# A change to a kernel

A Trainium2 kernel in Tile. Each change is traced through the code before it is run; then its result is given, and at the end why.

## The inputs

The reference program's inputs, by name, type and shape:

~~~text
x: float32 [3125, 128]
src: int32 [53125]
dst: int32 [53125]
edge_type_8: int32 [53125]
L0_gnn_W1: float32 [8, 128, 128]
L0_gnn_root1: float32 [128, 128]
L0_gnn_b1: float32 [128]
L0_gnn_W2: float32 [8, 128, 128]
L0_gnn_root2: float32 [128, 128]
L0_gnn_b2: float32 [128]
L0_gnn_W3: float32 [8, 128, 128]
L0_gnn_root3: float32 [128, 128]
L0_gnn_b3: float32 [128]
L1_gnn_W1: float32 [128, 128]
L1_gnn_b1: float32 [128]
L1_gnn_W2: float32 [128, 128]
L1_gnn_b2: float32 [128]
L1_gnn_gamma: float32 [128]
L1_gnn_beta: float32 [128]
~~~

## The kernel

This version passes the check below. Parts that the changes do not touch are left out, as marked.

~~~python
from contextlib import ExitStack
import numpy as np
import concourse.bass as bass
import concourse.tile as tile
from concourse import mybir
from concourse._compat import with_exitstack
F32 = mybir.dt.float32
F16 = mybir.dt.float16
BF16 = mybir.dt.bfloat16
F8 = mybir.dt.float8e4
I32 = mybir.dt.int32
AF = mybir.ActivationFunctionType
OP = mybir.AluOpType
AX = mybir.AxisListType
N, D, E, R = 3125, 128, 53125, 8
NT = 25
NP = NT * 128
TR = 104
T = 4 * TR
W = 64
EPS = 1e-5
LAST = E - (T - 1) * 128
EPAD = T * 128
SH, SW, ST, SI, SG = 256.0, 1024.0, 1024.0, 1024.0, 2048.0
SM = ST * SI
SR = SM / SH
D0 = (2304, 2048, 2048)
DLO = min(D0)
CD = 32
DH = 3136
NCH = (DH - DLO) // CD
CW = 288
NC4 = 12 * CW
GS = 4
NGRP = DH // GS
GC = 7
GP = NGRP // GC
NROW = EPAD // 16
INF = float("inf")
SIZE = {F16: 2, BF16: 2, F8: 1}
def window_base(t):
    c = ((t * 128 + 64) * N) // E - W // 2
    return max(0, min(NP - W, c - c % 2))
def blocks_below(d):
    cuts = list(range(0, d - 128, 512)) + [d - 128, d]
    return list(zip(cuts[:-1], cuts[1:]))
def pieces(t, blocks):
    b = window_base(t)
    out = []
    for k, (lo, hi) in enumerate(blocks):
        a, z = max(b, lo), min(b + W, hi)
        if a < z:
            out.append((k, a, z))
    return out
def tiles_below(d):
    return next((t for t in range(T) if window_base(t) >= d), T)
class Event:
    def __init__(self, n=1):
        self.n, self.t = n, 0.0
    def done(self, t):
        self.n -= 1
        self.t = max(self.t, t)
    def at(self):
        return self.t if self.n <= 0 else INF
class Slots:
    def __init__(self, n):
        self.free = [0.0] * n
    def at(self):
        return min(self.free) if self.free else INF
    def take(self):
        self.free.remove(min(self.free))
    def give(self, t):
        self.free.append(t)
class Thread:
    def __init__(self, gen, prio, t):
        self.gen, self.prio, self.t, self.last, self.req, self.wake = gen, prio, t, None, None, 0.0
class Plan:
    HOP, DMA_LAG, DMA_RATE = 80.0, 1900.0, 330.0
    def __init__(self):
        self.clock = dict.fromkeys(("PE", "ACT", "DVE", "POOL", "SP", "HW", "DMA"), 0.0)
        self.threads = []
        self.cur = Thread(None, 0, 0.0)
        self.landed = 0.0
    def spawn(self, prio, gen):
        th, cur = Thread(gen, prio, self.cur.t), self.cur
        self.cur = th
        self.step(th, None)
        self.cur = cur
# ... lines 89 to 125 left out
    def charge(self, key, cost):
        th = self.cur
        if key != th.last and th.last is not None:
            th.t += self.HOP
        th.t = self.clock[key] = max(self.clock[key], th.t) + cost
        th.last = key
    def dma(self, nbytes, ring):
        t = self.cur.t
        if not ring:
            t = self.clock["HW"] = max(self.clock["HW"], t) + 450.0
        t = max(self.clock["DMA"], t)
        self.clock["DMA"] = t + nbytes / self.DMA_RATE
        self.landed = self.clock["DMA"] + self.DMA_LAG
    def wait_dma(self):
        self.cur.wake = self.landed
    def done(self, ev, dma=False):
        ev.done(self.landed if dma else self.cur.t)
    def give(self, slots, dma=False):
        slots.give(self.landed if dma else self.cur.t)
class Engine:
    def __init__(self, plan, key, eng):
        self.plan, self.key, self.eng = plan, key, eng
# ... lines 148 to 173 left out
def drain(gen):
    try:
        while True:
            next(gen)
    except StopIteration as e:
        return e.value
def general_path(tc, pool, psH, psM, dram, x, out, srcL, keyL, tabH, weights, bc, g1, g2, vecs,
                 ident, before, i8, layernorm, norm_coefs):
    nc = tc.nc
    V, A, PE, G, SP = nc.vector, nc.scalar, nc.tensor, nc.gpsimd, nc.sync
    hD = dram.tile([NP, D], F32, name="hD")
    accD = dram.tile([NP + 128, D], F32, name="accD")
    cntD = dram.tile([NP + 128, R], F32, name="cntD")
    tv = tabH.rearrange("(n r) d -> n (r d)", r=R)
    with pool("gp") as gp, pool("gq", 2) as gq:
        zT = gp.tile([128, NP], F32, name="zT")
        x1 = gp.tile([128, NT, D], F32, name="x1")
        part = gp.tile([128, 1], F32, name="part")
        G.iota(part, pattern=[[0, 1]], base=NP, channel_multiplier=1, allow_small_or_imprecise_dtypes=True)
        zero = gp.tile([128, D], F32, name="zero")
        V.memset(zero, 0.0)
        def edge_loop(mode):
            with tc.For_i(0, T, 1) as t:
                si = gq.tile([128, 2], I32, name="si")
                SP.dma_start(si[:, 0:1], srcL[bass.ds(t * 128, 128)].rearrange("(p a) -> p a", a=1))
                SP.dma_start(si[:, 1:2], keyL[bass.ds(t * 128, 128)].rearrange("(p a) -> p a", a=1))
                kd = gq.tile([128, 2], I32, name="kd")
                V.tensor_single_scalar(kd[:, 0:1], si[:, 1:2], 3, op=OP.logical_shift_right)
                V.tensor_single_scalar(kd[:, 1:2], si[:, 1:2], R - 1, op=OP.bitwise_and)
                f = gq.tile([128, 4], F32, name="f")
                V.tensor_copy(f[:, 0:2], kd)
                V.tensor_copy(f[:, 2:3], si[:, 0:1])
                oh = gq.tile([128, R], F32, name="oh")
# ... lines 207 to 210 left out
                else:
                    ix = gq.tile([128, 1], I32, name="ix")
# ... lines 213 to 215 left out
                    msg = gq.tile([128, D], F32, name="msg")
                    G.indirect_dma_start(out=msg, out_offset=None, in_=tabH if mode == "rgcn" else hD,
                                         in_offset=bass.IndirectOffsetOnAxis(ap=ix, axis=0))
                if mode == "rgcn":
                    dc = gq.tile([128, 1], I32, name="dc")
                    V.tensor_scalar(dc, f[:, 0:1], float(NP), None, op0=OP.min)
                    cr = gq.tile([128, R], F32, name="cr")
# ... lines 223 to 225 left out
                    cw = gq.tile([128, 1], F32, name="cw")
# ... lines 227 to 230 left out
                pd = psM.tile([128, 128], F32, name="pd", tag="pm")
                db = gq.tile([128, 128], F32, name="db")
                V.tensor_copy(db, f[:, 0:1].to_broadcast([128, 128]))
                PE.transpose(pd, db, ident)
                eq = gq.tile([128, 128], F32, name="eq")
                V.tensor_scalar(eq, pd, f[:, 0:1], None, op0=OP.is_equal)
                lt = gq.tile([128, 128], F32, name="lt")
                V.tensor_tensor(lt, eq, after, op=OP.mult)
                dup = gq.tile([128, 3], F32, name="dup")
# ... lines 240 to 244 left out
                di = gq.tile([128, 1], I32, name="di")
                V.tensor_tensor(di, dup[:, 2:3], part, op=OP.add)
                pm = psH.tile([128, 128], F32, name="pm2", tag="ph")
                PE.matmul(pm[:, :wid], lhsT=eq, rhs=msg, start=True, stop=True)
                sm = gq.tile([128, D], F32, name="sm")
# ... lines 250 to 253 left out
        after = gp.tile([128, 128], F32, name="after")
        V.tensor_scalar(after, before, -1.0, 1.0, op0=OP.mult, op1=OP.add)
        V.tensor_tensor(after, after, ident, op=OP.subtract)
# ... lines 257 to 261 left out
        def norm_relu(i):
            rstd, nmr = layernorm([x1[:, i, :]], gq)
            h = gq.tile([128, D], F32, name="h")
            A.activation(h, x1[:, i, :], AF.Relu, bias=nmr[:, 0:1], scale=rstd[:, 0:1])
            return h
        def transposed(h):
            pt = psM.tile([128, 128], F32, name="ptg", tag="pm")
            PE.transpose(pt, h, ident)
            ht = gq.tile([128, 128], F32, name="ht")
            V.tensor_copy(ht, pt)
            return ht
# ... lines 273 to 275 left out
        for l in range(3):
            wl = gq.tile([128, R, D], F32, name="wl")
            SP.dma_start(wl, weights[l][0].rearrange("r i o -> i r o"))
            rl = gq.tile([128, D], F32, name="rl")
            SP.dma_start(rl, weights[l][1])
            for i in range(NT):
                h = gq.tile([128, D], F32, name="h")
                SP.dma_start(h, hD[i * 128:(i + 1) * 128, :])
                ht = transposed(h)
                hs = gq.tile([128, R * D], F32, name="hsg")
                for half in range(2):
                    ph = psH.tile([128, 512], F32, name="phg", tag="ph")
                    PE.matmul(ph, lhsT=ht, rhs=wl[:, half * 4:(half + 1) * 4, :], start=True, stop=True)
                    V.tensor_copy(hs[:, half * 512:(half + 1) * 512], ph)
                SP.dma_start(tv[i * 128:(i + 1) * 128, :], hs)
                pr = psH.tile([128, 128], F32, name="prg", tag="ph")
                PE.matmul(pr, lhsT=rl, rhs=ht, start=True, stop=True)
                rt = gq.tile([128, 128], F32, name="rtg")
# ... lines 294 to 297 left out
            for i in range(NT):
                h = gq.tile([128, D], F32, name="h")
# ... lines 300 to 311 left out
        zst = gp.tile([128, NT, 6], F32, name="zstg")
        for i in range(NT):
            n = min(128, N - i * 128)
            h = gq.tile([128, D], F32, name="h")
            SP.dma_start(h, accD[i * 128:(i + 1) * 128, :])
            ht = transposed(h)
            p1 = psH.tile([128, 128], F32, name="p1g", tag="ph")
            PE.matmul(p1, lhsT=g1, rhs=ht, start=True, stop=True)
            a1 = gq.tile([128, 128], F32, name="a1g")
            A.activation(a1, p1, AF.Relu, bias=vecs[:, 0:1])
            p2 = psH.tile([128, 128], F32, name="p2g", tag="ph")
# ... lines 323 to 326 left out
        for i in range(NT):
            n = min(128, N - i * 128)
            zn = gq.tile([128, 128], F32, name="zng")
            A.activation(zn, zT[:, i * 128:(i + 1) * 128], AF.Identity, bias=sc[:, 1:2], scale=sc[:, 0:1])
            pt = psM.tile([128, 128], F32, name="ptg", tag="pm")
            PE.transpose(pt, zn, ident)
            o = gq.tile([128, 128], F32, name="og")
# ... lines 334 to 336 left out
def gnn_kernel(ctx: ExitStack, tc: tile.TileContext, x, src, dst, etype,
# ... lines 338 to 340 left out
    P = Plan()
    V, A, PE, G, SP = (Engine(P, k, e) for k, e in (
        ("DVE", nc.vector), ("ACT", nc.scalar), ("PE", nc.tensor), ("POOL", nc.gpsimd), ("SP", nc.sync)))
    weights = ((w1, root1), (w2, root2), (w3, root3))
    def pool(name, bufs=1, space=None):
        kw = {} if space is None else dict(space=space)
        return tc.tile_pool(name=name, bufs=bufs, **kw)
    dram = ctx.enter_context(pool("dram", 1, bass.MemoryType.DRAM))
    psH = ctx.enter_context(pool("psH", 2, bass.MemoryType.PSUM))
    psO = ctx.enter_context(pool("psO", 2, bass.MemoryType.PSUM))
    psD = ctx.enter_context(pool("psD", 1, bass.MemoryType.PSUM))
    psB = ctx.enter_context(pool("psB", 2, bass.MemoryType.PSUM))
    psM = ctx.enter_context(pool("psM", 1, bass.MemoryType.PSUM))
    const = ctx.enter_context(pool("const"))
    manual = ExitStack()
    manual.enter_context(tc.manual_schedule())
    TG = [tiles_below(d) for d in D0]
    NG = (max(TG) + 31) // 32
    NU = (max(TG) + 15) // 16
    tab = [dram.tile([NP * R, 2, D], F16, name=f"tab{i}") for i in range(3)]
    tabS = dram.tile([NP * R, D], F32, name="tabS")
    dS = [dram.tile([128, 16, 2, W], F16, name=f"dS{i}") for i in range(NU)]
    invL = dram.tile([NC4 // (4 * CW), 128, 2, CW], F16, name="invL")
    invF = dram.tile([NC4 // (4 * CW), 128, CW], F32, name="invF")
    srcL = dram.tile([EPAD + 128], I32, name="srcL")
    keyL = dram.tile([EPAD + 128], I32, name="keyL")
    rowtab = dram.tile([NROW, 256], I32, name="rowtab")
    degd = dram.tile([NC4], F32, name="degd")
    dB = [dram.tile([128, NT, R * CD], F8, name=f"dB{i}") for i in range(NCH)]
    dA = [dram.tile([128, NT, 128], F16, name=f"dA{i}") for i in range(NT)]
# ... lines 371 to 376 left out
    work = mid.enter_context(pool("work", 2))
# ... lines 378 to 382 left out
    rp = rowp.enter_context(pool("rp"))
    sH, sO, sD, sB, sM = Slots(2), Slots(2), Slots(1), Slots(2), Slots(1)
    s_cB, s_cA, s_g, s_sw = Slots(3), Slots(2), Slots(5), Slots(3)
    s_up, s_hs, s_a, s_ib = Slots(2), Slots(2), Slots(2), Slots(2)
    s_fc, s_swf = Slots(2), Slots(2)
    s_lo, s_ke, s_T4, s_S = Slots(3), Slots(0), Slots(3), Slots(3)
    QUADS = [(q0, min(4, NT - q0)) for q0 in range(0, NT, 4)]
    def iota(shape, dt, pattern, base=0, cm=0, name=None, p=const):
        t = p.tile(shape, dt, name=name)
        G.iota(t, pattern=pattern, base=base, channel_multiplier=cm,
               allow_small_or_imprecise_dtypes=True)
        return t
    bad = const.tile([128, 8], F32, name="bad")
    V.memset(bad, 0.0)
    eps = const.tile([128, 1], F32, name="eps")
# ... lines 398 to 401 left out
    i128 = const.tile([128, 128, 4], F16, name="i128")
    i800 = const.tile([128, NT * GS * R], F16, name="i800")
    gkey = bld.tile([128, GC, GP], F32, name="gkey")
    T4s = [oneh.tile([128, 32, 32], BF16, name="T4", tag="keB") for _ in range(3)]
    def more_constants():
        yield "POOL", row_ev["src"]
        for T4 in T4s:
            G.memset(T4[:, :, R:32], 0.0)
            G.memset(T4[:, :, R:R + 1], 1.0)
        P.done(T4_ev)
        kw = dict(base=0, channel_multiplier=0, allow_small_or_imprecise_dtypes=True)
        for t, pattern in ((i128, [[1, 128], [0, 4]]), (i800, [[1, NT * GS * R]]),
                           (gkey, [[GP * GS * R, GC], [GS * R, GP]])):
            yield "POOL", got_ev["idx"]
            G.iota(t, pattern=pattern, **kw)
        P.done(iota_ev)
    T4_ev, iota_ev = Event(), Event()
    ident = const.tile([128, 128], F32, name="ident")
    V.tensor_scalar(ident, jmp, 0.0, None, op0=OP.is_equal)
    idh = const.tile([128, 128], F16, name="idh")
    V.tensor_scalar(idh, jmp, 0.0, None, op0=OP.is_equal)
    nid = st.tile([128, 128], F16, name="nid")
    V.tensor_scalar(nid, jmp, 0.0, -SH * SW / ST, op0=OP.is_equal, op1=OP.mult)
    idb = st.tile([128, 128], BF16, name="idb")
    V.tensor_scalar(idb, jmp, 0.0, None, op0=OP.is_equal)
    before = const.tile([128, 128], F32, name="before")
    V.tensor_scalar(before, jmp, 0.0, None, op0=OP.is_gt)
    ones = const.tile([128, 128], F32, name="ones")
    V.memset(ones, 1.0)
    onesb = const.tile([128, 1], BF16, name="onesb")
    V.memset(onesb, 1.0)
    zrow = const.tile([1, 512], BF16, name="zrow")
    V.memset(zrow, 0.0)
    hmax = const.tile([128, 4], F32, name="hmax")
    ga = const.tile([1, 4], F32, name="ga")
    bc = [const.tile([128, 1], F32, name=f"bt{l}") for l in range(3)]
    bs = [const.tile([128, 1], F32, name=f"bs{l}") for l in range(2)]
    g1 = const.tile([128, D], F32, name="g1")
    g2 = const.tile([128, D], F32, name="g2")
    vecs = const.tile([128, 4], F32, name="vecs")
    def inv_sqrt(r, v, wk, scale=1.0):
        t = wk.tile([128, 4], F32, name="nt")[:, :r.shape[1]]
        yield "ACT"
        A.activation(r, v, AF.Sqrt, bias=eps, scale=1.0)
        yield "DVE"
        V.reciprocal(r, r)
        V.scalar_tensor_tensor(t, v, EPS, r, op0=OP.add, op1=OP.mult)
        V.tensor_tensor(t, t, r, op=OP.mult)
        V.tensor_scalar(t, t, -0.5 * scale, 1.5 * scale, op0=OP.mult, op1=OP.add)
        V.tensor_tensor(r, r, t, op=OP.mult)
    def layernorm(tiles, wk, scale=1.0):
        n = len(tiles)
        mv = wk.tile([128, 4, 2], F32, name="mv", bufs=3)
        yield "DVE"
        st6 = wk.tile([128, 4, 6], F32, name="st6")
        for i, t in enumerate(tiles):
            V.bn_stats(st6[:, i, :], t)
        for i in range(n):
            V.bn_aggr(mv[:, i, :], st6[:, i, :])
        rstd = wk.tile([128, 4], F32, name="rstd", bufs=3)
        yield from inv_sqrt(rstd[:, :n], mv[:, :n, 1], wk, scale)
        nmr = wk.tile([128, 4], F32, name="nmr", bufs=3)
        V.scalar_tensor_tensor(nmr[:, :n], mv[:, :n, 0], -1.0, rstd[:, :n], op0=OP.mult, op1=OP.mult)
        return rstd, nmr
    def split(hi, lo, v, sc):
        yield "ACT"
        A.activation(hi, v, AF.Copy, scale=sc)
        yield "DVE"
        V.scalar_tensor_tensor(lo, v, sc, hi, op0=OP.mult, op1=OP.subtract)
    WL, w_ev = {}, [Event() for _ in range(3)]
    def prep_weights(l):
        w_, r_ = weights[l]
        wr = keep.tile([128, R + 1, D], F32, name="wr", bufs=2)
        ws = keep.tile([128, 2, R, D], F16, name="ws", bufs=2)
        rt = keep.tile([128, 2, D], F16, name="rt", bufs=2)
# ... lines 477 to 486 left out
    def bound_weights(l):
        yield "ACT", s_ke, w_ev[l]
        wab = oneh.tile([128, R + 1, D], BF16, name="keB", tag="keB")
        A.activation(wab, WL[l][0], AF.Abs)
        gm = bld.tile([1, 3], F32, name="gm")
        for i in range(3):
            yield "PE", sM
            pw = psM.tile([1, 3 * D], F32, name="pwa", tag="pm")
# ... lines 495 to 501 left out
    def bound_nodes(l):
        for i in range(5):
            yield "DVE", hn_ev[l]
            part = hT[l % 2][:, 0, i * 640:(i + 1) * 640]
            V.tensor_reduce(hparts[:, l, i:i + 1], part, axis=AX.X, op=OP.max)
        P.done(hmax_ev[l])
    hparts = const.tile([128, 3, 5], F32, name="hparts")
    hmax_ev, ga_ev = [Event() for _ in range(3)], Event(3)
    hT = [keep.tile([128, 2, NP], F16, name="hT0")]
    hn = [keep.tile([128, 2, NT, D], F16, name="hn0")]
    idx = keep.tile([128, T], I32, name="idx")
# ... lines 513 to 515 left out
    def h_table(l, n, hTs):
        tv = tab[l].rearrange("(n r) s d -> n r s d", r=R)
        slots = s_sw if l == 0 and n % 5 > 1 else s_hs
        c = slice(n * 128, (n + 1) * 128)
        for half in range(2):
            spare = l == 0 and (2 * n + half) % 3 == 2
            banks = sD if spare else sH
            yield ("PE", banks, slots, w_ev[l]) if half == 0 else ("PE", banks)
            if half == 0:
                if slots is s_sw:
                    hs = swp.tile([128, R, 2, D], F16, name="hs", tag="sw")
                else:
                    hs = work.tile([128, R, 2, D], F16, name="hs")
                ws = WL[l][1]
            if spare:
                ph = psD.tile([128, 4, D], F32, name="ph", tag="pu")
            else:
                ph = psH.tile([128, 4, D], F32, name="ph")
            r = slice(half * 4, half * 4 + 4)
            for i, (a, b) in enumerate(((0, 0), (0, 1), (1, 0))):
                PE.matmul(ph, lhsT=hTs[:, a, c], rhs=ws[:, b, r, :], start=i == 0, stop=i == 2)
            sc = ST / (SH * SW)
            yield "ACT"
            A.activation(hs[:, r, 0, :], ph, AF.Copy, scale=sc)
            e = "PE" if l == 0 and (n < 8 or half) else "DVE"
            yield e
            if e == "PE":
                PE.matmul(ph, lhsT=nid, rhs=hs[:, r, 0, :], start=False, stop=True, skip_group_check=True)
                yield "ACT"
                A.activation(hs[:, r, 1, :], ph, AF.Copy, scale=sc)
            else:
                V.scalar_tensor_tensor(hs[:, r, 1, :], ph, sc, hs[:, r, 0, :], op0=OP.mult, op1=OP.subtract)
            P.give(banks)
        yield "SP"
        SP.dma_start(tv[n * 128:(n + 1) * 128], hs)
        P.give(slots, dma=True)
        P.done(tab_ev[l], dma=True)
    def first_layer(qi):
        q0, n = QUADS[qi]
        yield "SP", s_g
        xt = gat.tile([128, 4, D], F32, name="xt", tag="g")
        if n == 4:
            SP.dma_start(xt, x[q0 * 128:(q0 + 4) * 128, :].rearrange("(t p) d -> p t d", p=128))
        else:
            V.memset(xt[:, 0, :], 0.0)
            SP.dma_start(xt[:N - 3072, 0, :], x[3072:N, :])
        P.wait_dma()
        rstd, nmr = yield from layernorm([xt[:, i, :] for i in range(n)], work, SH)
        yield "POOL"
        for i in range(n):
            G.tensor_scalar(xt[:, i, :], xt[:, i, :], rstd[:, i:i + 1], nmr[:, i:i + 1], op0=OP.mult, op1=OP.add)
        h = hn[0][:, :, q0:q0 + n, :]
        yield "ACT"
# ... lines 569 to 573 left out
        pt = psM.tile([128, 2, 4, 128], F16, name="pt", tag="pm")
        for s in range(2):
            for i in range(n):
                PE.transpose(pt[:, s, i, :], hn[0][:, s, q0 + i, :], idh)
        e = yield (["ACT", "DVE"],)
        v = hT[0][:, :, q0 * 128:(q0 + n) * 128].rearrange("p s (a b) -> p s a b", b=128)
        if e == "ACT":
            A.activation(v, pt[:, :, :n, :], AF.Copy)
# ... lines 582 to 585 left out
        for i in range(n):
            P.spawn(3, h_table(0, q0 + i, hT[0]))
    dlb = st.tile([128, T], BF16, name="dlb")
    ty = st.tile([128, T], BF16, name="ty")
    dl = rp.tile([128, T], F32, name="dl")
    rows, row_ev = {}, {n: Event() for n in ("dst", "typ", "src", "nxt")}
    got_ev = {n: Event() for n in ("dst", "typ", "idx")}
    base_bc = rp.tile([128, T], F32, name="base_bc")
    s_rt = Slots(2)
    rowtab_ev, rows_done = Event(), Event(4)
    def load_rows(name, ap, pad):
        yield "SP"
        r = rows[name] = rp.tile([TR, 4, 128], I32, name="r_" + name)
# ... lines 599 to 602 left out
        P.done(row_ev[name], dma=True)
        if name == "dst":
            nx = rows["nxt"] = rp.tile([TR, 1], I32, name="r_nxt")
# ... lines 606 to 608 left out
    def edge_rows(name):
        yield ("DVE", s_rt, row_ev["typ"], row_ev["src"] if name == "idx" else row_ev[name])
        f = rp.tile([TR, 4, 128], F32, name="f_" + name, tag="rt", bufs=2)
        if name == "idx":
            V.scalar_tensor_tensor(f, rows["src"], float(R), rows["typ"], op0=OP.mult, op1=OP.add)
        else:
            V.tensor_copy(f, rows[name])
        yield "PE", sB
        pt = psB.tile([128, TR, 4], F32, name="pe", tag="pb")
        for b in range(4):
# ... lines 619 to 627 left out
        else:
            V.tensor_copy(ty, pv)
        P.give(sB)
        P.done(got_ev[name])
        P.done(rows_done)
    def edge_tables():
        yield "DVE", s_rt, row_ev["dst"], row_ev["typ"], row_ev["src"]
        key8 = rp.tile([TR, 4, 128], I32, name="key8", tag="rt", bufs=2)
        V.scalar_tensor_tensor(key8, rows["dst"], float(R), rows["typ"], op0=OP.mult, op1=OP.add)
        padrow = rp.tile([1, 128], I32, name="padrow")
# ... lines 638 to 642 left out
        P.give(s_rt, dma=True)
# ... lines 644 to 648 left out
        P.done(rowtab_ev, dma=True)
        yield "DVE", s_rt, row_ev["nxt"], got_ev["dst"]
        v = rows["dst"].rearrange("r b c -> r (b c)")
        vio = rp.tile([TR, 512], F32, name="vio", tag="rt", bufs=2)
# ... lines 653 to 656 left out
        ext = rp.tile([128, 4], F32, name="ext")
# ... lines 658 to 664 left out
    inv = st.tile([128, 2, NC4], F16, name="inv")
# ... lines 666 to 668 left out
    NJ = len(clast)
# ... lines 670 to 673 left out
    def finish_counts(j):
        pc = cps[j]
        yield "DVE", s_fc
        cs = st.tile([128, CW], F32, name="cs", bufs=2)
        r0 = st.tile([128, CW], F32, name="r0", bufs=2)
# ... lines 679 to 684 left out
        P.done(deg_ev, dma=True)
        yield "DVE"
        V.reciprocal(r0, r0)
        i2 = st.tile([128, 2, CW], F16, name="i2", bufs=2)
# ... lines 689 to 700 left out
        P.done(inv_ev[j], dma=True)
    def positions(g):
        s = st.tile([128, 8, W, 4], BF16, name="Sg", bufs=3)
        v = dlb[:, g * 32:g * 32 + 32].rearrange("p (a b) -> p a b", b=4)
        V.tensor_tensor(s, v[:, :, None, :].to_broadcast([128, 8, W, 4]),
                        i64[:, None].to_broadcast([128, 8, W, 4]), op=OP.is_equal)
        return s
    def one_hots():
        for g in range(13):
            t0 = g * 32
            yield "DVE", s_S, s_T4, T4_ev, got_ev["dst"], got_ev["typ"]
            Sg[g] = positions(g)
            V.tensor_tensor(T4s[g % 3][:, :, 0:R], ty[:, t0:t0 + 32, None].to_broadcast([128, 32, R]),
                            i8[:, None, :].to_broadcast([128, 32, R]), op=OP.is_equal)
            P.done(S_ev[g])
    def store_TT(g, tt):
        e = yield (["ACT", "DVE"],)
        if e == "ACT":
            A.activation(TT[g], tt, AF.Copy)
        else:
            V.tensor_copy(TT[g], tt)
        P.give(sB)
        P.done(TT_ev[g])
    def counts():
        for g in range(13):
            T4 = T4s[g % 3]
            if g < NG:
                slots = s_cA if g < 6 else s_cB
                yield ("PE", S_ev[g], sB, slots) if g % 3 == 0 else ("PE", S_ev[g], sB)
                if g % 3 == 0:
                    TTb[g // 3] = (cA if g < 6 else cB).tile([128, 3, 8, 128], F16, name="TT",
                                                            tag="chA" if g < 6 else "chB")
                TT[g] = TTb[g // 3][:, g % 3]
                tt = psB.tile([128, 8, 128], BF16, name="tt", tag="pb")
# ... lines 735 to 737 left out
            for i in range(32):
                t = g * 32 + i
                new = [j for j in sorted({k // 4 for k, _, _ in cpieces[t]}) if j not in cps]
                if i % 8 == 0 or new:
                    yield ("PE", S_ev[g]) + (sO,) * len(new)
                for j in new:
                    cps[j] = psO.tile([128, CW], F32, name="pc", tag="po")
# ... lines 745 to 757 left out
    def factors():
        for g in range(NG):
# ... lines 760 to 763 left out
            for q0 in (0, 4):
                u = (t0 + 4 * q0) // 16
                if u >= NU:
                    continue
                yield ("PE", s_swf, TT_ev[g]) + evs
                sw = st.tile([128, 16, 2, W], F16, name="swf", bufs=2)
                for j in range(4):
                    yield "PE", sH
                    pp = psH.tile([128, 4, 2, W], F32, name="pp", tag="ph")
                    for q in range(4):
                        b = window_base(t0 + 4 * (q0 + q) + j)
                        PE.matmul(pp[:, q], lhsT=TT[g][32 * j:32 * j + R, q0 + q, :],
                                  rhs=inv[32 * j:32 * j + R, :, b:b + W], start=True, stop=True, skip_group_check=True)
                    yield "DVE"
                    V.tensor_tensor(sw[:, j:16:4], pp,
                                    sg[:, q0:q0 + 4, None, :, j].to_broadcast([128, 4, 2, W]), op=OP.mult)
                    P.give(sH)
                yield "SP"
# ... lines 782 to 784 left out
            P.give(s_S)
            if g % 3 == 2 or g == NG - 1:
                P.give(s_cA if g < 6 else s_cB)
        P.done(start_done)
    lo7 = bld.tile([128, GC, GP], F16, name="lo7")
    kA = bld.tile([128, GC, GP], F16, name="kA")
    kB = bld.tile([128, GC, GP], F32, name="kB")
    dec_ev = [Event() for _ in range(GC)]
    start_done = Event(2)
    s_dec, s_raw = Slots(2), Slots(3)
    def decode():
        yield "SP", rows_done, rowtab_ev, deg_ev, iota_ev
        rowp.close()
        decp = ExitStack()
        dec = decp.enter_context(pool("dec"))
        gs = dec.tile([GP, GC, GS], F32, name="gs")
        SP.dma_start(gs, degd[0:DH].rearrange("(c g d) -> g c d", c=GC, g=GP))
        P.wait_dma()
        yield "DVE"
        gsum = dec.tile([GP, GC], F32, name="gsum")
        V.tensor_reduce(gsum, gs, axis=AX.X, op=OP.add)
        gcum = dec.tile([GP, GC], F32, name="gcum")
        V.memset(gcum[:, 0:1], 0.0)
        for c in range(1, GC):
            V.tensor_tensor(gcum[:, c:c + 1], gcum[:, c - 1:c], gsum[:, c - 1:c], op=OP.add)
        yield "PE", sM
        pe0 = psM.tile([128, GC], F32, name="pe0", tag="pm")
        PE.matmul(pe0[0:GP, :], lhsT=before[0:GP, 0:GP], rhs=gsum, start=True, stop=False)
        PE.matmul(pe0[0:GP, :], lhsT=ones[0:GP, 0:GP], rhs=gcum, start=False, stop=True)
        yield "DVE"
        e0 = dec.tile([GP, GC], I32, name="e0")
        V.tensor_copy(e0, pe0[0:GP, :])
        ri = dec.tile([GP, GC], I32, name="ri")
        V.tensor_single_scalar(ri, e0, 4, op=OP.logical_shift_right)
        over = dec.tile([GP, GC], F32, name="over")
        V.tensor_copy(over, ri)
        V.scalar_tensor_tensor(over, over, -16.0, pe0[0:GP, :], op0=OP.mult, op1=OP.add)
        P.give(sM)
        V.tensor_tensor(over, over, gsum, op=OP.add)
        V.tensor_scalar(over, over, 128.5, None, op0=OP.is_ge)
        V.tensor_reduce(bad[0:GP, 5:6], over, axis=AX.X, op=OP.add)
        first = D0[0] // (GS * GP)
        left = Event(GC)
        for c in list(range(first, GC)) + list(range(first)):
            P.spawn(2, decode_part(dec, ri, c, left))
        yield "POOL", left
        decp.close()
        P.done(start_done)
    def decode_part(dec, ri, c, left):
        yield "POOL", s_raw
        raw = dec.tile([GP, 256], I32, name="raw", bufs=3)
# ... lines 836 to 839 left out
        rawf = dec.tile([GP, 256], F32, name="rawf", bufs=2)
# ... lines 841 to 843 left out
        pr = psM.tile([128, 2, GP], F32, name="prr", tag="pm")
# ... lines 845 to 847 left out
        v = dec.tile([128, GP], F32, name="v", bufs=2)
        V.tensor_tensor(v, pr[:, 1, :], gkey[:, c, :], op=OP.subtract)
        si = dec.tile([128, 3, GP], I32, name="si", bufs=2)
# ... lines 851 to 855 left out
        ok = dec.tile([128, GP], F32, name="ok", bufs=2)
# ... lines 857 to 859 left out
        vi = dec.tile([128, 2, GP], I32, name="vi", bufs=2)
        V.tensor_scalar(vi[:, 0, :], v, float(R - 1), None, op0=OP.add)
        V.tensor_single_scalar(vi[:, 1, :], vi[:, 0, :], 3, op=OP.logical_shift_right)
        hi1 = dec.tile([128, GP], F32, name="hi1", bufs=2)
        V.tensor_tensor(hi1, si[:, 2, :], ok, op=OP.mult)
        t1 = dec.tile([128, GP], F32, name="t1", bufs=2)
# ... lines 866 to 872 left out
    def second_half():
        yield "POOL", start_done
        start.close()
        keep2 = mid.enter_context(pool("keep2"))
        hT.append(keep2.tile([128, 2, NP], F16, name="hT1"))
        hn.append(keep2.tile([128, 2, NT, D], F16, name="hn1"))
        G.memset(hT[1][:, :, DH:NP], 0.0)
        G.memset(hn[1][:, :, NT - 1, :], 0.0)
        P.done(keep2_ev)
    sq = bld.tile([128, NT], F32, name="sq")
# ... lines 883 to 896 left out
    def col(t, g):
        return t.rearrange("p c g -> p (c g)")[:, g:g + 1]
    def cols(t, g):
        return t.rearrange("p c g -> p (c g)")[:, g:g + 4]
    def unit_hots():
        for k, (d, c) in enumerate(units):
            u = d // 16
            yield "DVE", s_lo, dec_ev[4 * u // GP]
            lo = oneh.tile([128, 128, 4], F16, name="lo")
            V.tensor_tensor(lo, i128, cols(lo7, 4 * u)[:, None, :].to_broadcast([128, 128, 4]), op=OP.is_equal)
            ke = oneh.tile([128, NT * GS, 4], F16, name="keA")
# ... lines 908 to 911 left out
            for i in range(4 if c is not None else 0):
                yield "DVE", s_ke
                kb = oneh.tile([128, NT * GS * R], F16, name="keB")
# ... lines 915 to 917 left out
    def put_A(pa, out, ev):
        e = yield (["ACT", "DVE"],)
        if e == "ACT":
            A.activation(out, pa, AF.Copy)
        else:
            V.tensor_copy(out, pa)
        P.give(sB)
        P.done(ev)
    def put_B(pb, out, ev):
        e = yield (["ACT", "DVE"],)
        if e == "ACT":
            A.activation(out, pb, AF.Copy, saturate=False)
        else:
            V.tensor_copy(out, pb, saturate=False)
        P.give(sB)
        P.done(ev)
    def store_A(n, ch, m, ev, check):
        yield "SP", ev
        SP.dma_start(dA[n][:, :, 0:16 * m], ch[:, :, 0:16 * m])
        P.done(dA_ev[n], dma=True)
        if check:
            yield "PE", sM
            ps = psM.tile([128, 128], F32, name="psq", tag="pm")
# ... lines 941 to 947 left out
        P.give(s_cA, dma=True)
    def store_B(c, v, ev, keep_it):
        yield "SP", ev
        SP.dma_start(dB[c], v)
        P.done(dB_ev[c], dma=True)
        if not keep_it:
            P.give(s_cB, dma=True)
    def builder():
        chA = None
        for k, (d, c) in enumerate(units):
            n = d // 128
            first = d % 128 == 0
            if first:
                m = min(8, (DH - d) // 16)
                evA = Event(m)
            new = c is not None and d % CD == 0
            yield ("PE", u_ev[k], sB) + (s_cA,) * first + (s_cB,) * new
            if first:
                chA = cA.tile([128, NT, 128], F16, name="chA")
            if new:
                evB = Event(CD // 16 * 8)
                chB = cB.tile([128, NT, R, CD], F8, name="chB")
# ... lines 970 to 974 left out
            pa = psB.tile([128, 4, NT, GS], F32, name="pa", tag="pb")
# ... lines 976 to 980 left out
            for i in range(4 if c is not None else 0):
                for h0_, h1_ in ((0, 13), (13, 25)):
                    yield "PE", sB, u_kb[k][i]
                    pb = psB.tile([128, 13, GS, R], F32, name="pb")
                    n_ = h1_ - h0_
                    PE.matmul(pb[:, 0:n_], lhsT=lo[:, :, i], rhs=hot[k][2 + i][:, h0_ * 32:h1_ * 32],
                              start=True, stop=True)
                    o = d % CD + 4 * i
                    P.spawn(1, put_B(pb[:, 0:n_], chB[:, h0_:h1_, :, o:o + 4].rearrange("p h r d -> p h d r"), evB))
                P.give(s_ke)
            P.give(s_lo)
            if (d + 16) % 128 == 0 or d + 16 == DH:
                P.spawn(5, store_A(n, chA, m, evA, c is not None))
            if c is not None and (d + 16) % CD == 0:
                P.spawn(5, store_B(c, vB, evB, c >= C0[0]))
    def loader():
        for l in (1, 2):
            for c in chunks[l]:
                yield "SP", s_cB, dB_ev[c]
                ch = cB.tile([128, NT, R * CD], F8, name="chB")
# ... lines 1001 to 1004 left out
        for c in range(NT):
# ... lines 1006 to 1008 left out
            ch = (cA if c % 5 > 2 else cB).tile([128, NT, 128], F16, name="chG", tag="chA" if c % 5 > 2 else "chB")
# ... lines 1010 to 1012 left out
    def as_f32(t):
        return t.rearrange("p s n -> p (s n)").bitcast(F32)
    def finish_nodes(l, lo, hi, ps, slots):
        w = hi - lo
        q0, n = lo // 128, (w + 127) // 128
        yield "DVE", s_a, keep2_ev, bias_ev
        a = work.tile([128, 512], F32, name="a")
        if l < 2:
            t, nn = hT[(l + 1) % 2], hn[(l + 1) % 2]
            V.tensor_scalar(a[:, :w], ps, SH / SM, bs[l], op0=OP.mult, op1=OP.add)
            yield "ACT"
# ... lines 1024 to 1029 left out
            pt = psM.tile([128, 2, 4, 128], F16, name="pt", tag="pm")
# ... lines 1031 to 1033 left out
            for i in range(n):
                P.spawn(3, h_table(l + 1, q0 + i, t))
            e = yield (["ACT", "DVE"],)
            if e == "ACT":
                A.activation(nn[:, :, q0:q0 + n, :], pt[:, :, :n, :], AF.Copy)
            else:
                V.tensor_copy(nn[:, :, q0:q0 + n, :], pt[:, :, :n, :])
            P.give(sM)
            P.done(hn_ev[l + 1])
# ... lines 1043 to 1049 left out
        pt = psM.tile([128, 4, 128], F32, name="ptx", tag="pm")
        for i in range(n):
            PE.transpose(pt[:, i, :], a[:, i * 128:(i + 1) * 128], ident)
        P.give(s_a)
        q = slice(q0, q0 + n)
        yield "DVE", x_ev
        V.tensor_tensor(xs[:, q, :], xs[:, q, :], pt[:, :n, :], op=OP.add)
        P.give(sM)
        rstd, nmr = yield from layernorm([xs[:, q0 + i, :] for i in range(n)], work)
        yield "DVE", s_up
        h2 = work.tile([128, 4, D], F32, name="h2", tag="up")
        for i in range(n):
            V.tensor_scalar(h2[:, i, :], xs[:, q0 + i, :], rstd[:, i:i + 1], nmr[:, i:i + 1], op0=OP.mult, op1=OP.add)
        yield "ACT"
        A.activation(hn[1][:, 0, q, :], h2[:, :n, :], AF.Relu, scale=SG)
# ... lines 1065 to 1067 left out
        for i in range(n):
            P.done(h2_ev[q0 + i])
        V.tensor_tensor(xs[:, q, :], xs[:, q, :], h2[:, :n, :], op=OP.add)
        P.give(s_up)
# ... lines 1072 to 1081 left out
    def load_x():
        nonlocal xs
        yield "SP", hn_ev[2], hmax_ev[1]
        xs = as_f32(hT[1]).rearrange("p (t d) -> p t d", d=D)
        V.memset(xs[:, NT - 1, :], 0.0)
        SP.dma_start(xs[:, 0:NT - 1, :], x[0:3072, :].rearrange("(t p) d -> p t d", p=128))
        SP.dma_start(xs[:N - 3072, NT - 1, :], x[3072:N, :])
        P.done(x_ev, dma=True)
    def root(l, po, lo, hi):
        rt, h = WL[l][2], hT[l % 2]
        for i, (a, b) in enumerate(((0, 0), (0, 1), (1, 0))):
            PE.matmul(po, lhsT=rt[:, a, :], rhs=h[:, b, lo:hi], start=i == 0, stop=False, skip_group_check=True)
# ... lines 1094 to 1096 left out
    def gather():
        for l in range(3):
            for t0 in range(0, TG[l], 4):
                yield "POOL", s_g, tab_ev[l], got_ev["idx"]
                rows_of[l, t0] = gat.tile([128, 4, 2, D], F16, name="g")
                for t in range(t0, min(t0 + 4, TG[l])):
                    if t > t0:
                        yield "POOL"
                    G.indirect_dma_start(out=rows_of[l, t0][:, t - t0].rearrange("p s d -> p (s d)"), out_offset=None,
                                         in_=tab[l].rearrange("n s d -> n (s d)"),
                                         in_offset=bass.IndirectOffsetOnAxis(ap=idx[:, t:t + 1], axis=0))
                    P.done(g_ev[l][t], dma=True)
    def load_factors():
        for l in range(3):
            for u in range((TG[l] + 15) // 16):
                yield "SP", s_sw, dS_ev[u], tab_ev[l]
                sw_tile[l, u] = swp.tile([128, 16, 2, W], F16, name="sw")
                SP.dma_start(sw_tile[l, u], dS[u])
                P.done(sw_ev[l][u], dma=True)
    def sparse():
        for l in range(3):
# ... lines 1118 to 1120 left out
            for t in range(TG[l]):
                ps = pieces(t, bl)
                for k, a, z in ps:
                    if k not in po:
                        lo, hi = bl[k]
                        yield "PE", sO, hn_ev[l], deg_ev
                        po[k] = psO.tile([128, 512], F32, name="po")
# ... lines 1128 to 1131 left out
                for k, a, z in ps:
                    lo, hi = bl[k]
                    for s, w in ((0, 0), (0, 1), (1, 0)):
                        PE.matmul(po[k][:, a - lo:z - lo], lhsT=g[:, t % 4, s, :], rhs=sw[:, t % 16, w, a - b:z - b],
                                  start=False, stop=s == 1 and last[k] == t, skip_group_check=True)
                for k, a, z in ps:
                    if last[k] == t:
                        lo, hi = bl[k]
                        P.spawn(1, finish_nodes(l, lo, hi, po.pop(k)[:, :hi - lo], sO))
                if t % 4 == 3 or t == TG[l] - 1:
                    P.give(s_g)
                if t % 16 == 15 or t == TG[l] - 1:
                    P.give(s_sw)
    inv_all = Event(NJ)
    def scale_up(pu, up, ib, o, ev):
        yield "DVE"
        V.tensor_tensor(up[:, :, o:o + CD], pu, ib, op=OP.mult)
        P.give(sD)
        P.give(s_ib)
        P.done(ev)
    def relations(l, up, lo, n, ev):
        yield "PE", ev, sH, keep2_ev
        pw = psH.tile([128, 128], F32, name="pw", tag="ph")
        root(l, pw[:, :n], lo, lo + n)
        for r in range(R):
            if r % 2 == 0:
                yield "PE"
            PE.matmul(pw[:, :n], lhsT=WL[l][0][:, r, :], rhs=up[:, r, 0:n],
                      start=False, stop=r == R - 1, skip_group_check=True)
        P.give(s_up)
        P.spawn(1, finish_nodes(l, lo, lo + n, pw[:, :n], sH))
    def dense():
        for l in range(3):
            for c in chunks[l]:
# ... lines 1166 to 1169 left out
                if o == 0:
# ... lines 1171 to 1173 left out
                    up = work.tile([128, R, 128], F32, name="up")
                yield "SP", s_ib
                ib = work.tile([128, R, CD], F32, name="ibc")
# ... lines 1177 to 1179 left out
                pu = psD.tile([128, R, CD], F32, name="pu")
                for h in range(NT):
                    if h % 2 == 0 and h:
                        yield "PE"
                    for s in range(2):
                        PE.matmul(pu, lhsT=hn[l % 2][:, s, h, :], rhs=ch[:, h, :],
                                  start=h == 0 and s == 0, stop=h == NT - 1 and s == 1)
                P.give(s_cB)
                P.spawn(0, scale_up(pu, up, ib, o, upv))
                if o + CD == n:
                    P.spawn(2, relations(l, up, d - o, n, upv))
    zst = bld.tile([128, NT, 6], F32, name="zst")
    z_ev = Event(13)
    zT = as_f32(hT[0])
    def tile_order():
        frac = {}
        for lo, hi in blocks[2]:
            for n in range(lo // 128, hi // 128):
                frac[n] = hi / D0[2]
        for n in range(D0[2] // 128, NT):
            frac[n] = ((n + 1) * 128 - D0[2]) / (NP - D0[2])
        return sorted(range(NT), key=lambda n: (frac[n], n))
    def gin(p):
        cs = [c for c in (2 * p, 2 * p + 1) if c < NT]
        wid = [min(N - c * 128, 128) for c in cs]
        w = sum(wid)
        yield ("PE", sB) + tuple(chunk_ev.setdefault((3, c), Event()) for c in cs)
        pz = psB.tile([128, 2, 256], F32, name="pz", tag="pb")
        PE.matmul(pz, lhsT=zrow[:, 0:128], rhs=zrow, start=True, stop=False, skip_group_check=True)
# ... lines 1209 to 1221 left out
        zlo = work.tile([128, 256], F32, name="zlo", tag="ibc")
        A.activation(zlo[:, :w], pz[:, 1, :w], AF.Copy, scale=1.0 / SG)
        yield "DVE", s_a
        za = work.tile([128, 512], F32, name="za", tag="a")
        zin, a1 = za[:, 0:256], za[:, 256:512]
        V.scalar_tensor_tensor(zin[:, :w], pz[:, 0, :w], 1.0 / SG, zlo[:, :w], op0=OP.mult, op1=OP.add)
        P.give(sB)
        P.give(s_ib)
        yield "PE", sH
        p1 = psH.tile([128, 256], F32, name="p1", tag="ph")
        PE.matmul(p1[:, :w], lhsT=g1, rhs=zin[:, :w], start=True, stop=True)
        yield "ACT"
        A.activation(a1[:, :w], p1[:, :w], AF.Relu, bias=vecs[:, 0:1])
        P.give(sH)
        yield "PE", sH
        p2 = psH.tile([128, 256], F32, name="p2", tag="ph")
        PE.matmul(p2[:, :w], lhsT=g2, rhs=a1[:, :w], start=True, stop=True)
# ... lines 1239 to 1241 left out
        A.activation(zT[:, d:d + w], p2[:, :w], AF.Identity, bias=vecs[:, 1:2])
        P.give(sH)
        yield "DVE"
        for i, c in enumerate(cs):
            V.bn_stats(zst[:, c, :], zT[:, c * 128:c * 128 + wid[i]])
        P.done(z_ev)
    def gin_all():
        yield "PE", chunk_ev.setdefault((3, 0), Event())
        for p in range(13):
            P.spawn(10 + p, gin(p))
    def norm_coefs(zst, wk):
        zm = wk.tile([128, 2], F32, name="zm")
        sc = wk.tile([128, 2], F32, name="sc")
        yield "DVE"
        V.bn_aggr(zm, zst)
        yield from inv_sqrt(sc[:, 0:1], zm[:, 1:2], wk)
        V.tensor_tensor(sc[:, 0:1], sc[:, 0:1], vecs[:, 2:3], op=OP.mult)
        V.scalar_tensor_tensor(sc[:, 1:2], zm[:, 0:1], sc[:, 0:1], vecs[:, 3:4], op0=OP.mult, op1=OP.subtract)
        V.tensor_scalar(sc[:, 1:2], sc[:, 1:2], -1.0, None, op0=OP.mult)
        return sc
    def last_quad(qi, sc):
        q0, n = QUADS[qi]
        q = slice(q0, q0 + n)
        e = yield (["ACT", "DVE"], s_a)
        zn = work.tile([128, 4, 128], F32, name="zn", tag="a")
# ... lines 1267 to 1273 left out
        pt = psB.tile([128, 4, 128], F32, name="ptz", tag="pb")
# ... lines 1275 to 1278 left out
        o = gat.tile([128, 4, 128], F32, name="o", tag="g")
# ... lines 1280 to 1286 left out
        P.give(s_g, dma=True)
    def last():
        yield "DVE", z_ev, xs_ev
        V.memset(zT[:, N:NP], 0.0)
        sc = yield from norm_coefs(zst, bld)
        for qi in range(len(QUADS)):
            P.spawn(2, last_quad(qi, sc))
    flagi = const.tile([1, 1], I32, name="flagi")
    def verdict():
# ... lines 1296 to 1298 left out
        hm = bld.tile([1, 4], F32, name="hm")
        yield "PE", sM
        ph = psM.tile([1, 4, 128], F32, name="pmh", tag="pm")
# ... lines 1302 to 1304 left out
        V.tensor_reduce(hm, ph, axis=AX.X, op=OP.max)
        P.give(sM)
        bd = bld.tile([1, 6, 3], F32, name="bd")
# ... lines 1308 to 1316 left out
        pbad = psM.tile([1, 8], F32, name="pbad", tag="pm")
        PE.matmul(pbad, lhsT=ones[:, 0:1], rhs=bad, start=True, stop=True)
        flag = const.tile([1, 2], F32, name="flag")
# ... lines 1320 to 1336 left out
    def later(ev, *gens):
        yield "SP", ev
        for prio, g in gens:
            P.spawn(prio, g)
    P.cur.t = 0.0
# ... lines 1342 to 1371 left out
_INS = ["x", "src", "dst", "edge_type_8", "L0_gnn_W1", "L0_gnn_root1", "L0_gnn_b1", "L0_gnn_W2",
        "L0_gnn_root2", "L0_gnn_b2", "L0_gnn_W3", "L0_gnn_root3", "L0_gnn_b3", "L1_gnn_W1",
        "L1_gnn_b1", "L1_gnn_W2", "L1_gnn_b2", "L1_gnn_gamma", "L1_gnn_beta"]
def kernel(**inputs):
# ... lines 1376 to 1379 left out
    for name in _INS:
        a = np.ascontiguousarray(inputs[name])
        arrays[f"in_{name}_dram"] = a
        args.append(nc.dram_tensor(f"in_{name}_dram", a.shape, mybir.dt.from_np(a.dtype), kind="ExternalInput").ap())
    bases = np.array([window_base(t) for t in range(T)], np.float32)
    arrays["in_bases_dram"] = bases
    args.append(nc.dram_tensor("in_bases_dram", bases.shape, F32, kind="ExternalInput").ap())
    args.append(nc.dram_tensor("out_0_dram", [N, D], F32, kind="ExternalOutput").ap())
# ... lines 1388 to 1392 left out
~~~

## The check

Each version is built for the chip and then run in the instruction-level simulator with its race detector on. The run must end, and the outputs must be finite and agree with the reference within bounds. A version can fail by a data race, a semaphore race, a deadlock, NaN or inf, wrong values, a read of memory that it has not written, or a refusal by the build. The simulator fills memory that was never written with NaN and refuses most reads of bytes that still belong to an earlier tile. Tile gives a tile its slot at its first write; tiles of one tag take their slots in the order in which the code first writes them, while other ready work may be reordered; a deadlock over slots is found when the kernel is built. The race detector takes semaphore waits and drains, with what follows from them, as order. Queue order serves between TensorE's matmuls and transposes, except in the row-tile case below; on another engine it does not order a compute instruction's write after an earlier compute instruction's read, whatever the distance. It also counts as data races, when nothing orders them, two engines on one PSUM bank and 32-partition quadrant, reads included; two matmuls from different row tiles of one tiling mode into one bank and quadrant; and two Pool instructions in which different Q7 cores both read or both write the same 16 partitions, the cores being counted from each operand's start partition. A wait on an engine's compute instruction covers its earlier compute instructions. Most reads of SBUF or PSUM bytes last written under another tensor's name are refused, padding included.

## Change 1, to the kernel above

~~~diff
--- before.py
+++ after.py
@@ -440,7 +440,7 @@
     g2 = const.tile([128, D], F32, name="g2")
     vecs = const.tile([128, 4], F32, name="vecs")
     def inv_sqrt(r, v, wk, scale=1.0):
-        t = wk.tile([128, 4], F32, name="nt")[:, :r.shape[1]]
+        t = wk.tile([128, 4], F32, name="nt", bufs=5)[:, :r.shape[1]]
         yield "ACT"
         A.activation(r, v, AF.Sqrt, bias=eps, scale=1.0)
         yield "DVE"
@@ -451,16 +451,16 @@
         V.tensor_tensor(r, r, t, op=OP.mult)
     def layernorm(tiles, wk, scale=1.0):
         n = len(tiles)
-        mv = wk.tile([128, 4, 2], F32, name="mv", bufs=3)
-        yield "DVE"
-        st6 = wk.tile([128, 4, 6], F32, name="st6")
+        yield "DVE", s_ln
+        mv = wk.tile([128, 4, 2], F32, name="mv", bufs=5)
+        st6 = wk.tile([128, 4, 6], F32, name="st6", bufs=5)
         for i, t in enumerate(tiles):
             V.bn_stats(st6[:, i, :], t)
         for i in range(n):
             V.bn_aggr(mv[:, i, :], st6[:, i, :])
-        rstd = wk.tile([128, 4], F32, name="rstd", bufs=3)
+        rstd = wk.tile([128, 4], F32, name="rstd", bufs=5)
         yield from inv_sqrt(rstd[:, :n], mv[:, :n, 1], wk, scale)
-        nmr = wk.tile([128, 4], F32, name="nmr", bufs=3)
+        nmr = wk.tile([128, 4], F32, name="nmr", bufs=5)
         V.scalar_tensor_tensor(nmr[:, :n], mv[:, :n, 0], -1.0, rstd[:, :n], op0=OP.mult, op1=OP.mult)
         return rstd, nmr
     def split(hi, lo, v, sc):
@@ -537,7 +537,7 @@
             sc = ST / (SH * SW)
             yield "ACT"
             A.activation(hs[:, r, 0, :], ph, AF.Copy, scale=sc)
-            e = "PE" if l == 0 and (n < 8 or half) else "DVE"
+            e = "PE" if l == 0 and (n < 8 or half or n > 20) else "DVE"
             yield e
             if e == "PE":
                 PE.matmul(ph, lhsT=nid, rhs=hs[:, r, 0, :], start=False, stop=True, skip_group_check=True)
@@ -564,6 +564,7 @@
         yield "POOL"
         for i in range(n):
             G.tensor_scalar(xt[:, i, :], xt[:, i, :], rstd[:, i:i + 1], nmr[:, i:i + 1], op0=OP.mult, op1=OP.add)
+        P.give(s_ln)
         h = hn[0][:, :, q0:q0 + n, :]
         yield "ACT"
         A.activation(h[:, 0], xt[:, :n, :], AF.Relu)
@@ -584,7 +585,7 @@
         P.give(sM)
         P.done(hn_ev[0])
         for i in range(n):
-            P.spawn(3, h_table(0, q0 + i, hT[0]))
+            P.spawn(1, h_table(0, q0 + i, hT[0]))
     dlb = st.tile([128, T], BF16, name="dlb")
     ty = st.tile([128, T], BF16, name="ty")
     dl = rp.tile([128, T], F32, name="dl")
@@ -768,8 +769,8 @@
                 yield ("PE", s_swf, TT_ev[g]) + evs
                 sw = st.tile([128, 16, 2, W], F16, name="swf", bufs=2)
                 for j in range(4):
-                    yield "PE", sH
-                    pp = psH.tile([128, 4, 2, W], F32, name="pp", tag="ph")
+                    yield "PE", sB
+                    pp = psB.tile([128, 4, 2, W], F32, name="pp", tag="pb")
                     for q in range(4):
                         b = window_base(t0 + 4 * (q0 + q) + j)
                         PE.matmul(pp[:, q], lhsT=TT[g][32 * j:32 * j + R, q0 + q, :],
@@ -777,7 +778,7 @@
                     yield "DVE"
                     V.tensor_tensor(sw[:, j:16:4], pp,
                                     sg[:, q0:q0 + 4, None, :, j].to_broadcast([128, 4, 2, W]), op=OP.mult)
-                    P.give(sH)
+                    P.give(sB)
                 yield "SP"
                 SP.dma_start(dS[u], sw)
                 P.give(s_swf, dma=True)
@@ -791,6 +792,7 @@
     kB = bld.tile([128, GC, GP], F32, name="kB")
     dec_ev = [Event() for _ in range(GC)]
     start_done = Event(2)
+    s_ln = Slots(5)
     s_dec, s_raw = Slots(2), Slots(3)
     def decode():
         yield "SP", rows_done, rowtab_ev, deg_ev, iota_ev
@@ -1060,6 +1062,7 @@
         h2 = work.tile([128, 4, D], F32, name="h2", tag="up")
         for i in range(n):
             V.tensor_scalar(h2[:, i, :], xs[:, q0 + i, :], rstd[:, i:i + 1], nmr[:, i:i + 1], op0=OP.mult, op1=OP.add)
+        P.give(s_ln)
         yield "ACT"
         A.activation(hn[1][:, 0, q, :], h2[:, :n, :], AF.Relu, scale=SG)
         A.activation(h2[:, :n, :], h2[:, :n, :], AF.Relu)
~~~

### Trace

1. Hunks in order.
- a. `inv_sqrt`: tag `nt` gets `bufs=5` in whichever pool `wk` is (among them `work`, `bld`, `gq`).
- b. `layernorm`: `yield "DVE", s_ln` comes first. Tags `mv`, `rstd`, `nmr` go from 3 to 5 slots; `st6` goes from the pool default to 5.
- c. `h_table`: layer 0, half 0, n = 21..24 takes the PE path (`nid`, `ph` in psH or psD).
- d. `first_layer`: `P.give(s_ln)` after the Pool `tensor_scalar` loop.
- e. Layer-0 `h_table` priority 3 becomes 1.
- f. `factors`: `pp` moves from psH/`ph`/`sH` to psB/`pb`/`sB`, with its give.
- g. `s_ln = Slots(5)`.
- h. `finish_nodes`: `P.give(s_ln)` after the `h2` loop.

2. Is `s_ln` bound before use? It is a closure name, read when a `layernorm` generator is first stepped. `spawn` steps at once, but every printed spawn lies inside a generator, and those start after `P.cur.t = 0.0`, far below `s_ln = Slots(5)`. The form `yield "DVE", <Slots>` matches `yield "DVE", s_fc`. The name is bound in time.

3. Do takes and gives balance?
- `first_layer`: QUADS has 7 entries (q0 = 0, 4, ..., 20 with n = 4; q0 = 24 with n = 1). Each takes one slot in `layernorm` and gives it after `yield "POOL"` and the loop.
- Trips 0..4 take the five slots. Trip 5 also needs `s_g` (5 slots) first. Between take and give there are only bare engine yields ("ACT", "DVE", "POOL"), so each holder reaches its give. Trip 6 ends with all five free.
- `finish_nodes` with l = 2: one take, then `yield "DVE", s_up`, then the give.
- Can an `s_up` holder wait on `s_ln`? `relations` gives `s_up` before it spawns `finish_nodes`. `dense` takes it for `up` and waits on chunks, `s_ib` and psD in the printed lines. `finish_nodes` takes `s_up` only after it holds `s_ln`. No cycle appears.
- `general_path` calls `layernorm([...], gq)` and unpacks the result directly, so it receives a wrapped form. The wrapper is left out. The printed `drain` discards yielded values, so nothing is taken there.
- Lines 1072 to 1081 are left out; the printed code has these two plan callers only.

4. Do five slots cover the live tiles?
- `mv` is written by `bn_aggr` after the take and last read by the `nmr` instruction.
- `st6` is written and read in one DVE segment.
- `rstd` is first written by `A.activation(r, v, AF.Sqrt, ...)`. `rstd` and `nmr` are last read by `G.tensor_scalar(xt..., rstd, nmr)` or `V.tensor_scalar(h2..., rstd, nmr)`.
- Both gives stand after those reads are emitted. A sixth tile's first write therefore comes after all accessors of a freed tile in program order, and Tile's release supplies the wait.
- At most five tiles of each tag are live against five slots. `nt` is written and read inside one DVE segment.
- Within one pool every `nt` tile comes from the same line, so the `bufs` value agrees.

5. Space. Per partition in `work`: `mv` 32 B × 2 more, `st6` 96 B × 3 more, `rstd` and `nmr` 16 B × 2 more each, `nt` 16 B × 3 more. That is 64 + 288 + 32 + 32 + 48 = 464 B before padding. `bld` gains four `nt` slots, 64 B before padding, and `gq` gains as much as `work`. Several pools are defined in left-out lines, so the total cannot be formed. The growth is well under 1 KiB per pool before padding.

6. Hunk c, n = 21, half 0: 2n = 42, 42 % 3 = 0, psH. n = 22: 44 % 3 = 2, spare, psD tag `pu`. n = 23: 46 % 3 = 1, psH. n = 24: 48 % 3 = 0, psH.
- `ph` is [128, 4, 128] fp32, 2048 B, one whole bank owned by the live tile.
- Three matmuls accumulate, ACT copies `hs[:, r, 0, :] = sc * ph`, then `PE.matmul(ph, lhsT=nid, rhs=hs[:, r, 0, :], start=False)` runs.
- The Trainium skill, "PSUM — Partial Sum Buffer", states that a matmul without the first flag adds where the written-bit is set, and that ScalarE accesses leave the bits alone. No other start-flagged matmul enters this bank before `P.give(banks)`, so the bits are still set.
- `nid` is −SH·SW/ST = −256 on the diagonal and sc = 1/256. So `ph` becomes ph − 256·hi, and sc·ph gives sc·ph_old − hi, the value the DVE branch computed.
- Bank conflict with the ACT read? The matmul reads `hs` written by that same activation, so it waits on it. The second activation reads `ph` after the matmul.
- Lifetime of `nid` (pool `st`): half 1 of the same thread reads `nid` later for every n, so half 0 adds no later read than the thread already has.

7. Hunk e. The order of emission shifts; which resources could that break? `h_table` guards `hs` with `s_sw` or `s_hs`, `ph` with `sH` or `sD`, and the weights with `w_ev[0]`. It is spawned after `hT[0]` for its quad is written. With `factors` off `sH`, contention on psH falls. `gather` and `load_factors` still wait on `tab_ev[l]`. Could `start.close()` precede the last `nid` read? It needs `start_done`, which comes after all of `factors` and all seven `decode_part` threads, themselves behind `deg_ev`. `Plan.step` and `run` are left out, so the timing and the sense of the priority number cannot be replayed from the printed lines. This stays a small open risk.

8. Hunk f, size. `pp` is 4·2·64·4 = 2048 B, one bank. Tag `pb` already holds `tt` at 8·128·2 = 2048 B and `pz` at 2048 B, so psB stays at 2 banks. The total remains 2+2+1+2+1 = 8.

9. Hunk f, row tiles. Trip j uses `lhsT=TT[g][32*j:32*j+R]`: row tiles 0, 32, 64, 96.
- All four q matmuls into one `pp` share j.
- `factors` is one thread: it takes `sB`, emits four matmuls, emits the DVE `tensor_tensor` reading all of `pp`, then gives.
- If j = 1 lands in the other slot, the banks differ. If it reuses the slot of j = 0, its first write waits for the release, which depends on the DVE read, which waited on the j = 0 matmuls. That is a semaphore chain.
- For a slot last used by `tt`, `pa` or `pb`, the chain runs through `store_TT`, `put_A` or `put_B`, whose copy precedes `P.give(sB)`.
- Each `pp[:, q]` is written with `start=True` and never accumulated. Later starts clear bits, not data, and all 128 partitions × 512 columns are written under the name `pp` before the read.

10. Hunk f, slot cycles. `factors` holds `s_swf`, `s_S` and the `TT` slot (`s_cA` or `s_cB`) while it asks for `sB`. Does an `sB` holder wait for those?
- `counts` asks `S_ev[g], sB, slots` in one yield, and `builder` asks `sB` with `s_cA`/`s_cB` in one yield; both forms existed alongside other `sB` users.
- `tt` is freed by `store_TT`, which needs only an engine; `put_A` and `put_B` likewise.
- `gin` holds `sB` while asking for `s_a`, but runs long after `factors`.
- Takes equal gives: four per unit. The hand-over of `tt` (lines 735 to 737) is left out.
No cycle shows in the printed lines.

11. Weighing. No fault is certain on any schedule. The riskiest new access is the row-tiled matmul into `pp` in a shared psB bank. It is closed by `V.tensor_tensor(sw[:, j:16:4], pp, ...)` standing before `P.give(sB)`. What remains open is SBUF headroom for the extra slots and the changed emission order against pool closes, neither shown to fail. The version is expected to pass.

Verdict before the run: it passes the check (chance of passing: 75 in 100).

### Result

The version passed the check.

## Why change 1 passed

A near version deadlocked:

~~~text
DeadlockException: Deadlock detected!
Tile mv_420 (needed by I-504, InstBNStatsAggregate from kernel.py::172) is waiting for a slot of tag 'mv' (without tag= or offset=, a tile's tag is its name) of pool 'work' (bufs=3); all of that tag's slots are held by mv_286, mv_289, mv_362.
If the tiles on a line above must be live at the same time, raise bufs= for their tag or give some of them another tag.
  line 1388, in kernel: with tile.TileContext(nc) as tc:
~~~

From that version to this one:

~~~diff
--- before.py
+++ after.py
@@ -441,5 +441,5 @@
     vecs = const.tile([128, 4], F32, name="vecs")
     def inv_sqrt(r, v, wk, scale=1.0):
-        t = wk.tile([128, 4], F32, name="nt")[:, :r.shape[1]]
+        t = wk.tile([128, 4], F32, name="nt", bufs=5)[:, :r.shape[1]]
         yield "ACT"
         A.activation(r, v, AF.Sqrt, bias=eps, scale=1.0)
@@ -452,14 +452,14 @@
     def layernorm(tiles, wk, scale=1.0):
         n = len(tiles)
-        mv = wk.tile([128, 4, 2], F32, name="mv", bufs=3)
-        yield "DVE"
-        st6 = wk.tile([128, 4, 6], F32, name="st6")
+        yield "DVE", s_ln
+        mv = wk.tile([128, 4, 2], F32, name="mv", bufs=5)
+        st6 = wk.tile([128, 4, 6], F32, name="st6", bufs=5)
         for i, t in enumerate(tiles):
             V.bn_stats(st6[:, i, :], t)
         for i in range(n):
             V.bn_aggr(mv[:, i, :], st6[:, i, :])
-        rstd = wk.tile([128, 4], F32, name="rstd", bufs=3)
+        rstd = wk.tile([128, 4], F32, name="rstd", bufs=5)
         yield from inv_sqrt(rstd[:, :n], mv[:, :n, 1], wk, scale)
-        nmr = wk.tile([128, 4], F32, name="nmr", bufs=3)
+        nmr = wk.tile([128, 4], F32, name="nmr", bufs=5)
         V.scalar_tensor_tensor(nmr[:, :n], mv[:, :n, 0], -1.0, rstd[:, :n], op0=OP.mult, op1=OP.mult)
         return rstd, nmr
@@ -565,4 +565,5 @@
         for i in range(n):
             G.tensor_scalar(xt[:, i, :], xt[:, i, :], rstd[:, i:i + 1], nmr[:, i:i + 1], op0=OP.mult, op1=OP.add)
+        P.give(s_ln)
         h = hn[0][:, :, q0:q0 + n, :]
         yield "ACT"
@@ -792,4 +793,5 @@
     dec_ev = [Event() for _ in range(GC)]
     start_done = Event(2)
+    s_ln = Slots(5)
     s_dec, s_raw = Slots(2), Slots(3)
     def decode():
@@ -1061,4 +1063,5 @@
         for i in range(n):
             V.tensor_scalar(h2[:, i, :], xs[:, q0 + i, :], rstd[:, i:i + 1], nmr[:, i:i + 1], op0=OP.mult, op1=OP.add)
+        P.give(s_ln)
         yield "ACT"
         A.activation(hn[1][:, 0, q, :], h2[:, :n, :], AF.Relu, scale=SG)
~~~

The weak place is the `mv` tag. `V.bn_aggr(mv[:, i, :], ...)` writes a tile, and its last read is the `nmr` instruction, two yields later ("ACT", then "DVE"). Other `layernorm` threads can emit their `bn_aggr` in that gap.

In the near version `mv` had `bufs=3` and its first write stood behind a bare `yield "DVE"`, while `s_g = Slots(5)` admits up to five `first_layer` threads. The message gives the rule: `mv_420`, needed by I-504, waits for a slot, and all three are held by `mv_286`, `mv_289` and `mv_362`. Likely their `nmr` instructions stood behind I-504 on DVE, so no release could come. The message does not name the caller; `first_layer` is likely. Tile found this while building, so no program existed.

The original kernel has the same `bufs=3` lines and passes. No printed line bounds the live `mv` tiles to three there; likely only the plan's emission order did.

This version makes the bound explicit. `yield "DVE", s_ln` with `Slots(5)` precedes the first write, `mv`, `st6`, `rstd` and `nmr` have `bufs=5`, and each `P.give(s_ln)` follows the last emitted read of `rstd` and `nmr`. A sixth tile is written only after an earlier tile's readers are emitted. No run of `bufs=5` without `s_ln` is shown. The pass is a simulator result and settles nothing about the chip.

The trace in hindsight. Steps 3 and 4 decided it: takes match gives, and five holders meet five slots. Step 11 ranked `pp` in psB as riskiest, while the near version failed on the `mv` slots that step 4 closed. The result settles SBUF headroom (step 5) and, for this check, the order of `start.close()` against the `nid` reads (step 7). Resting on left-out lines: the `layernorm` wrapper and the `s_up` take and the waits on chunks and psD in `dense`, which step 3 calls printed although only `yield "SP", s_ib` is, the four extra `nt` slots, which assume one buffer for `bld` (step 5), `st` closing with `start` (step 7), and the hand-over of `tt` (step 10).

To carry over. When a change shifts priorities or resources in a planner that interleaves generator threads, count for each tile that lives across a yield how many threads can hold one at once, and compare that with the tag's `bufs`. Check that a counter of the same size is taken before the first write and given after the last read.
